# A change to a kernel

A Trainium2 kernel in raw Bass. Each change is traced through the code before it is run; then its result is given, and at the end why.

## The inputs

The reference program's inputs, by name, type and shape:

~~~text
x: float32 [6250, 512]
src: int32 [100000]
dst: int32 [100000]
L0_gnn_t_emb: float32 [256]
L0_gnn_W: float32 [512, 512]
L0_gnn_b: float32 [512]
L0_gnn_Wt: float32 [256, 512]
L0_gnn_bt: float32 [512]
L1_gnn_Wl1: float32 [512, 512]
L1_gnn_Wr1: float32 [512, 512]
L1_gnn_b1: float32 [512]
L1_gnn_Wl2: float32 [512, 512]
L1_gnn_Wr2: float32 [512, 512]
L1_gnn_b2: float32 [512]
~~~

## The kernel

This version passes the check below. Parts that the changes do not touch are left out, as marked.

~~~python
import concourse.bass as bass
from concourse import mybir
from contextlib import ExitStack
def gnn_resnorm(nc, x, src, dst, t_emb, w0, b0, wt, bt, wl1t, wr1t, b1, wl2t, wr2t, b2, out):
    fp32, f32r, bf16 = mybir.dt.float32, mybir.dt.float32r, mybir.dt.bfloat16
    i32, u16 = mybir.dt.int32, mybir.dt.uint16
    ALU, ACT = mybir.AluOpType, mybir.ActivationFunctionType
    N, D = x.shape
    E = src.shape[0]
    P = 128
    T = -(-N // P)
    TAIL = N - (T - 1) * P
    KD = D // P
    KE = t_emb.shape[0] // P
    EPS = 1e-5
    TILE_BITS = 63
    assert T + 1 <= TILE_BITS
    CH = 2
    GROUP = CH * P
    SLOTS = 8
    HR = 4
    PIECES = ((0, 344), (344, 680), (680, CH * D))
    NG = -(-(-(-E // GROUP)) // SLOTS) * SLOTS
    REAL = -(-E // GROUP)
    NBLK = NG // SLOTS
    FEW, MOST = (0, 4), (0, 1, 3, 4, 6, 7)
    SECTIONS = (((0, 29, FEW), (29, NBLK, MOST)), ((0, NBLK, MOST),), ((0, NBLK, MOST),))
    HIS = len(MOST)
    assert set(FEW) <= set(MOST)
    NC = NG * CH
    QC = 7
    CQ = NC // QC
    NW = NG // HR
    SB = -(-NG // P)
    PR = 3
    LEAD = 2
    FIN_LAG = 3
    DEV_LAG = FIN_LAG + 1
    NORM_LAG = DEV_LAG + 1
    STORE_LAG = NORM_LAG + 1
    assert STORE_LAG == FIN_LAG + 3
    ROOT_WINDOWS = 0.75 * NW
    ROOTS_DONE = 42
    assert ROOTS_DONE * SLOTS // HR > ROOT_WINDOWS + 2 * SLOTS // HR
    NL = 3
    EC = -(-E // P)
    HB = 34
    EPAD = NG * GROUP
    NB, BT = 7, T // 7
    assert EC % HB == 0 and NB * BT == T and EC // HB % 2 == 1
    assert CQ * QC == NC and CQ <= P and NG - REAL == 1 and NBLK % 2 == 1 and EPAD > P * EC
    ctx = ExitStack()
    with ctx:
        def sb(name, shape, dt, scope=ctx):
            return scope.enter_context(nc.sbuf_tensor(name, shape, dt))
        def pb(name, shape, dt):
            return ctx.enter_context(nc.psum_tensor(name, shape, dt))
        def sem(name):
            return ctx.enter_context(nc.semaphore(name))
        src_rows = nc.dram_tensor("src_rows", [NG, GROUP], i32, kind="Internal").ap()
        dst_rows = nc.dram_tensor("dst_rows", [NG, GROUP], i32, kind="Internal").ap()
        tables = [nc.dram_tensor(f"table{n}", [(T + 2) * P, D], fp32, kind="Internal").ap() for n in range(NL)]
        X = sb("X", [P, T, D], fp32)
        idx_tab = sb("idx_tab", [P, NC], fp32)
        dst_tab = sb("dst_tab", [P, NC + CH], fp32)
        tile_base = sb("tile_base", [P, T + 1], fp32)
        ended = sb("ended", [1, LEAD + 1 + SB * P], i32)
        rooted = sb("rooted", [1, 1 + P], i32)
        brow = sb("brow", [P, D], f32r)
# ... lines 70 to 80 left out
        unsorted = sb("unsorted", [1, 8], i32)
        idx_ring = sb("idx_ring", [P, 2 * SLOTS * CH], i32)
        early = ExitStack()
        dst_nat = sb("dst_nat", [P, EC], i32, early)
# ... lines 85 to 122 left out
        rooted_w = sb("rooted_w", [P, 2], fp32, mid)
        win_last = sb("win_last", [P, 1], fp32, mid)
        mid.close()
        hi = sb("hi", [P, HIS, CH, D], f32r)
        oh = sb("oh", [P, SLOTS, CH, P], f32r)
        oh_next = sb("oh_next", [P, CH, P], f32r)
        W = sb("W", [P, 2, KD, D], fp32)
        selfbuf = sb("selfbuf", [P, D], fp32)
        agg = sb("agg", [P, D], fp32)
        selfT = sb("selfT", [P, D], fp32)
        aggT = sb("aggT", [P, D], fp32)
        hbuf = sb("hbuf", [P, D], fp32)
        sort = ExitStack()
        sort_src = sb("sort_src", [P, EC], i32, sort)
        sort_dst = sb("sort_dst", [P, EC], i32, sort)
        sort_tile_i = sb("sort_tile_i", [P, EC], i32, sort)
        sort_tile = sb("sort_tile", [P, EC], fp32, sort)
        sort_skip = sb("sort_skip", [P, EC], fp32, sort)
        before = sb("before", [P, P], fp32, sort)
        not_before = sb("not_before", [P, P], fp32, sort)
        sort_oh = sb("sort_oh", [P, T], fp32, sort)
        sort_at = sb("sort_at", [P, 2, T], fp32, sort)
        place = sb("place", [P, 1], fp32, sort)
        place_i = sb("place_i", [P, 1], i32, sort)
        edge_val = sb("edge_val", [P, 2], i32, sort)
        sort.close()
        raw = sb("raw", [P, SLOTS, CH, D], fp32)
        sum_ps = pb("sum_ps", [P, 2 * D], fp32)
        aggT_ps = pb("aggT_ps", [P, D], fp32)
        selfT_ps = pb("selfT_ps", [P, D], fp32)
        prod_ps = pb("prod_ps", [P, PR * D], fp32)
        root_ps = pb("root_ps", [P, D], fp32)
        hist_ps = root_ps
        tmp_ps = [prod_ps[:, n * D:(n + 1) * D] for n in range(PR)] + [sum_ps[:, 0:D]]
        names = """edges_copied pad_made dst_loaded x_loaded consts_made oh_ready oh_used hist_done deg_made
            total_ps rows_loaded rows_cast src_ps dst_ps tabs_made loads_done bias_ps b0_made b0_all_ps b1_all_ps bias_made x_biased ended_made
            staged stage_stored0 stage_stored1 zero_stored wl_loaded wr_loaded chain rows_ready gathered hi_ready
            pe_done self_loaded sum_ready agg_ready aggT_done aggT_ready prod_ready prod_read next_made next_used
            selfT_done selfT_ready root_ready root_added root_taken
            mean_ready squares_made rstd_ready norm_ready x_stored h_stored h_ready x_reloaded idx_copied
            out_stored ended_ps slot_claimed x_tail_zero""".split()
        names += """order_read order_ps order_known sort_loaded sort_consts sort_oh_made sort_ranked sort_placed
            sort_counted sort_scattered sort_taken sort_read sort_made sort_done""".split()
        S = {n: sem(n) for n in names}
        slot_full = [sem(f"slot_full{n}") for n in range(SLOTS)]
        block = ctx.enter_context(nc.Block())
        X2 = X[:, :, :].rearrange("p t d -> p (t d)")
        lo = raw[:, :, :, :].bitcast(f32r)
        def tile_of_x(t1):
            return X2[:, bass.ds(t1 * D - D, D)]
        def column(per_node, t1):
            return per_node[:, bass.ds(t1 - 1, 1)]
        def product(t1):
            return prod_ps[:, bass.ds((t1 % PR) * D, D)]
        def sums_of(L, t1, cols=D):
            return sum_ps[:, bass.ds(((t1 + T * L) % 2) * D, cols)]
        def rounded(n):
            return hi[:, MOST.index(n), :, :]
        def sections(L):
            before = sum((last - first) * len(split) for layer in SECTIONS[:L] for first, last, split in layer)
            for first, last, split in SECTIONS[L]:
                yield first, last, split, before
                before += (last - first) * len(split)
        def ended_before(which, g, groups):
            return nc.values_load_multi_w_load_instructions(
                ended[0:1, bass.ds(g + LEAD, groups + 1)], engines=[which], min_val=0, max_val=T,
                skip_runtime_bounds_check_because="a count of the T tiles, made by a sum of T comparisons")[1]
        def rooted_before(which, b):
            return nc.values_load_multi_w_load_instructions(
                rooted[0:1, bass.ds(b * (SLOTS // HR), SLOTS // HR + 1)], engines=[which], min_val=0, max_val=T + 1,
                skip_runtime_bounds_check_because="held between 0 and T + 1 when it is made")[1]
        def lagged(t1, lag):
            return nc.s_assert_within(t1 - lag, 1, T, skip_runtime_bounds_check_because="the first tiles are left out")
        def each(eng, first, end, part, most=T):
            with eng.If(end > first):
                with eng.Fori(first & TILE_BITS, end) as t:
                    part(nc.s_assert_within(t + 1, 1, most, skip_runtime_bounds_check_because="a tile of the graph"))
                eng.nop()
        def load_columns(eng, buf, skip):
            for p0, p1 in ((0, P // 16 * 14), (P // 16 * 14, P - 1)):
                eng.dma_start(buf[p0:p1, :], dst[p0 * EC + skip:p1 * EC + skip].rearrange("(p c) -> p c", c=EC)
                              ).then_inc(S["dst_loaded"], 16)
            left = E - (P - 1) * EC - skip
            eng.dma_start(buf[P - 1:P, 0:left], dst[E - left:E].rearrange("(a c) -> a c", a=1)
                          ).then_inc(S["dst_loaded"], 16)
            eng.wait_ge(S["pad_made"], 1)
            eng.dma_start(buf[P - 1:P, left:EC], hpad[0:1, 0:EC - left]).then_inc(S["dst_loaded"], 16)
        @block.sync
        def _(sp):
            load_columns(sp, dst_nat, 0)
            full = E // GROUP * GROUP
            for rows, edges in ((src_rows, src), (dst_rows, dst)):
                flat = rows.rearrange("g e -> (g e)")
                sp.dma_start(flat[0:full].rearrange("(g e) -> g e", e=GROUP),
                             edges[0:full].rearrange("(g e) -> g e", e=GROUP)).then_inc(S["edges_copied"], 16)
# ... lines 218 to 222 left out
            for n in range(NL):
                for j in range(2):
                    sp.dma_start(tables[n][(T + j) * P:(T + j + 1) * P, :].rearrange("p (c e) -> p c e", e=P // 2),
                                 zeros[:, :].bitcast(fp32).unsqueeze(1).to_broadcast([P, 2 * D // P, P // 2])
                                 ).then_inc(S["zero_stored"], 16)
            sp.wait_ge(S["x_tail_zero"], 1)
            sp.dma_start(X[0:TAIL, T - 1, :], x[(T - 1) * P:N, :]).then_inc(S["x_loaded"], 16)
            for a in range(0, T - 1, 8):
# ... lines 231 to 234 left out
            with sp.If(sp.value_load(unsorted[0:1, 0:1], min_val=0, max_val=EPAD) > 0):
                for rows, buf in ((src_rows, sort_src), (dst_rows, sort_dst)):
                    flat = rows.rearrange("g e -> (g e)")
                    sp.dma_start(buf[:, :],
                                 flat[0:P * EC].rearrange("(p c) -> p c", p=P)).then_inc(S["sort_loaded"], 16)
                sp.wait_ge(S["sort_done"], 2)
            sp.nop()
            sp.wait_ge(S["hist_done"], 1)
            for rows, buf in ((dst_rows, drow_nat), (src_rows, src_nat)):
                flat = rows.rearrange("g e -> (g e)")
                sp.dma_start(buf[0:CQ, :, :],
                             flat.rearrange("(q p e) -> p q e", p=CQ, e=P)).then_inc(S["rows_loaded"], 16)
# ... lines 247 to 253 left out
            def load_weights(n, w, done):
                sp.dma_start(W[:, n, :, :], w.rearrange("(k p) d -> p k d", p=P)).then_inc(S[done], 16)
            sp.wait_ge(S["tabs_made"], 2)
            sp.wait_ge(S["bias_made"], 1)
            sp.wait_ge(S["stage_stored0"], 16 * 4)
            sp.wait_ge(S["stage_stored1"], 16 * 3)
            for L in range(NL):
                if L == 0:
# ... lines 262 to 271 left out
                def landed(blk, n):
                    fills = NBLK if n < SLOTS - 1 else NBLK - 1
                    sp.wait_ge(slot_full[n], blk * (16 * CH) + 16 * CH * (fills * L + 1))
                    sp.sem_inc(S["gathered"], 1)
                with sp.Fori(0, ROOTS_DONE) as blk:
                    for n in range(SLOTS):
                        landed(blk, n)
                if L == 1:
                    sp.wait_ge(S["root_ready"], T + 2)
                    load_weights(1, wr2t, "wr_loaded")
                with sp.Fori(ROOTS_DONE, NBLK - 1) as blk:
                    for n in range(SLOTS):
# ... lines 284 to 286 left out
                sp.wait_ge(S["pe_done"], NG * (L + 1))
                sp.sem_inc(S["gathered"], 1)
        @block.gpsimd
        def _(pool):
            nc.gpsimd.memset(hpad[0:1, :], -1).then_inc(S["pad_made"], 1)
            nc.gpsimd.memset(X[:, T - 1, :], 0.0).then_inc(S["x_tail_zero"], 1)
            nc.gpsimd.iota(iota_lo[:, :, :], [[1, P], [0, HB]], base=0, channel_multiplier=0,
                           allow_small_or_imprecise_dtypes=True)
            nc.gpsimd.memset(zeros[:, :], 0.0)
            nc.gpsimd.memset(ones[:, :], 1.0)
            nc.gpsimd.memset(ended[0:1, 0:LEAD + 1], 0)
            nc.gpsimd.memset(rooted[0:1, 0:1], 0)
            nc.gpsimd.memset(dst_tab[:, NC:NC + CH], -1.0)
            nc.gpsimd.iota(tile_base[:, :], [[P, T + 1]], base=0, channel_multiplier=0,
                           allow_small_or_imprecise_dtypes=True)
# ... lines 302 to 314 left out
            with pool.If(pool.value_load(unsorted[0:1, 0:1], min_val=0, max_val=EPAD) > 0):
# ... lines 316 to 320 left out
                with pool.Fori(0, EC) as c:
                    pool.wait_ge(S["sort_placed"], c + 1)
                    for k, rows in enumerate((src_rows, dst_rows)):
                        pool.sem_inc(S["sort_taken"], 1)
                        nc.gpsimd.indirect_dma_start(
                            out=rows.rearrange("g (e a) -> (g e) a", a=1),
                            out_offset=bass.IndirectOffsetOnAxis(ap=place_i[:, 0:1], axis=0),
                            in_=edge_val[:, k:k + 1], in_offset=None,
                            bounds_check=last_edge, oob_is_err=False).then_inc(S["sort_scattered"], 16)
                pool.wait_ge(S["sort_done"], 2)
            pool.nop()
            pool.wait_ge(S["zero_stored"], 16 * 2 * NL)
            for L in range(NL):
                if L == 0:
                    pool.wait_ge(S["stage_stored0"], 16 * 4)
                    pool.wait_ge(S["stage_stored1"], 16 * 3)
                elif L == 1:
                    pool.wait_ge(S["x_stored"], 16 * T)
                else:
                    pool.wait_ge(S["h_stored"], 16 * (T + DEV_LAG + 1))
                def gather(blk, half, groups):
                    pool.wait_ge(S["idx_copied"], blk + (NBLK * L + 1))
                    for n in range(groups):
                        pool.wait_ge(S["pe_done"], blk * SLOTS + (NG * L + n + 1))
                        pool.sem_inc(S["slot_claimed"], 1)
                        for j in range(CH):
                            at = (half * SLOTS + n) * CH + j
                            nc.gpsimd.indirect_dma_start(
                                out=raw[:, n, j, :], out_offset=None, in_=tables[L][:, :],
                                in_offset=bass.IndirectOffsetOnAxis(ap=idx_ring[:, at:at + 1], axis=0),
                            ).then_inc(slot_full[n], 16)
                first = L * NBLK % 2
                with pool.Fori(0, NBLK - 1, 2) as blk:
                    gather(blk, first, SLOTS)
                    gather(blk + 1, 1 - first, SLOTS)
                gather(NBLK - 1, first, SLOTS - 1)
        @block.vector
        def _(dve):
            v = nc.vector
            count = [0]
            def link(ins):
                count[0] += 1
                ins.then_inc(S["chain"], 1)
                dve.wait_ge(S["chain"], count[0])
            def split_bias(row, high, low):
                link(v.tensor_copy(high[0:2, :].bitcast(f32r), row[0:2, :]))
                link(v.tensor_tensor(low[0:2, :], row[0:2, :], high[0:2, :], ALU.subtract))
                link(v.tensor_scalar(high[0:2, :], high[0:2, :], ident[0:2, 0:1], None, ALU.mult))
                v.scalar_tensor_tensor(brow[0:2, :], low[0:2, :], ident[0:2, 1:2], high[0:2, :], ALU.mult,
                                       ALU.add).then_inc(S["bias_made"], 1)
            dve.sem_inc(S["prod_read"], PR)
            dve.sem_inc(S["mean_ready"], DEV_LAG)
            dve.sem_inc(S["rstd_ready"], NORM_LAG)
            dve.sem_inc(S["norm_ready"], STORE_LAG)
            dve.sem_inc(S["root_added"], FIN_LAG)
            dve.wait_ge(S["dst_loaded"], 16 * 8)
            v.tensor_scalar(dst_hi_i[:, :], dst_nat[:, :], 7, None, ALU.arith_shift_right)
            link(v.tensor_scalar(dst_lo_i[:, :], dst_nat[:, :], P - 1, None, ALU.bitwise_and))
            v.tensor_copy(dst_hi[:, :], dst_hi_i[:, :])
            v.tensor_scalar(next_hi_i[:, :], dst_next[:, :], 7, None, ALU.arith_shift_right)
            link(v.tensor_copy(dst_lo[:, :], dst_lo_i[:, :]))
            link(v.tensor_copy(next_hi[:, :], next_hi_i[:, :]))
            link(v.tensor_tensor(falls[:, :], dst_hi[:, :], next_hi[:, :], ALU.is_gt))
            v.scalar_tensor_tensor(falls[:, :], next_hi[:, :], 0.0, falls[:, :], ALU.is_ge, ALU.mult,
                                   accum_out=fall_sum[:, :]).then_inc(S["order_read"], 1)
            dve.wait_ge(S["consts_made"], 1)
            dve.wait_ge(S["order_ps"], 1)
            v.tensor_copy(unsorted[0:1, 0:1], aggT_ps[0:1, 0:1]).then_inc(S["order_known"], 1)
            def one_hots(b, half):
                dve.wait_ge(S["oh_used"], b + 1)
                lo_b = dst_lo[:, bass.ds(b * HB, HB)].unsqueeze(1).to_broadcast([P, P, HB])
                hi_b = dst_hi[:, bass.ds(b * HB, HB)].unsqueeze(1).to_broadcast([P, T, HB])
                v.tensor_tensor(oh_lo[:, half, :, :], iota_lo[:, :, :], lo_b, ALU.is_equal)
                v.tensor_tensor(oh_hi[:, half, :, :], iota_lo[:, 0:T, :], hi_b,
                                ALU.is_equal).then_inc(S["oh_ready"], 1)
            with dve.Fori(0, EC // HB - 1, 2) as b:
                one_hots(b, 0)
                one_hots(b + 1, 1)
            one_hots(EC // HB - 1, 0)
            dve.wait_ge(S["hist_done"], 1)
            dve.wait_ge(S["edges_copied"], 6 * 16)
            dve.wait_ge(S["consts_made"], 3)
# ... lines 403 to 408 left out
            dve.wait_ge(S["total_ps"], 1)
            link(v.tensor_copy(n_t[:, :], tmp_ps[0][:, 0:T]))
            link(v.tensor_tensor_scan(end_t[:, :], ones[:, 0:T], n_t[:, :], 0.0, ALU.mult, ALU.add))
            v.tensor_tensor(grp_f[:, 0, :], end_t[:, :], n_t[:, :], ALU.subtract)
            link(v.tensor_scalar(grp_f[:, 1, :], end_t[:, :], -1.0, None, ALU.add))
            dve.wait_ge(S["order_known"], 1)
            with dve.If(dve.value_load(unsorted[0:1, 0:1], min_val=0, max_val=EPAD) > 0):
# ... lines 416 to 425 left out
                with dve.Fori(0, EC) as c:
# ... lines 427 to 440 left out
                    dve.wait_ge(S["sort_read"], c * 3 + 3)
                    dve.sem_inc(S["sort_placed"], 1)
                    dve.wait_ge(S["sort_counted"], c + 1)
                    dve.wait_ge(S["sort_scattered"], (c + 1) * 32)
                dve.sem_inc(S["sort_done"], 1)
            dve.nop()
            link(v.tensor_copy(grp_i[:, 1, :], grp_f[:, 1, :]))
# ... lines 448 to 471 left out
            dve.wait_ge(S["b1_all_ps"], 1)
            v.tensor_copy(b1_all[:, :], sum_ps[:, D:2 * D])
            dve.wait_ge(S["ended_ps"], 1)
            v.tensor_copy(ended[0:1, LEAD + 1:LEAD + 1 + SB * P], hist_ps[0:1, 0:SB * P])
            v.tensor_copy(rooted[0:1, 1:1 + P], aggT_ps[0:1, 0:P])
            dve.wait_ge(S["src_ps"], 1)
            v.tensor_copy(idx_tab[:, 0:4 * CQ], tmp_ps[0][:, 0:4 * CQ])
            v.tensor_copy(idx_tab[:, 4 * CQ:NC], tmp_ps[1][:, 0:NC - 4 * CQ]).then_inc(S["tabs_made"], 1)
            dve.wait_ge(S["dst_ps"], 1)
            v.tensor_copy(dst_tab[:, 0:4 * CQ], tmp_ps[2][:, 0:4 * CQ])
            v.tensor_copy(dst_tab[:, 4 * CQ:NC], tmp_ps[3][:, 0:NC - 4 * CQ]).then_inc(S["tabs_made"], 1)
            dve.wait_ge(S["tabs_made"], 2)
            dve.wait_ge(S["b0_all_ps"], 1)
            for t in range(T):
                if t % BT == 0:
                    dve.wait_ge(S["staged"], t // BT + 1)
                v.tensor_tensor(X[:, t, :], selfT_ps[:, :], X[:, t, :], ALU.add).then_inc(S["x_biased"], 1)
            dve.wait_ge(S["x_biased"], T)
            dve.wait_ge(S["stage_stored0"], 16 * 4)
            dve.wait_ge(S["stage_stored1"], 16 * 3)
            def own_rows(L, r):
                with dve.If(r > 1):
                    prev = nc.s_assert_within(r - 1, 1, T, skip_runtime_bounds_check_because="round 1 is left out")
                    dve.wait_ge(S["root_ready"], r + (T + 1) * (L - 1))
                    if L == 1:
                        v.tensor_tensor(tile_of_x(prev), root_ps[:, :], b1_all[:, :],
                                        ALU.add).then_inc(S["root_added"], 1)
                    else:
                        v.tensor_tensor(tile_of_x(prev), root_ps[:, :], tile_of_x(prev),
                                        ALU.add).then_inc(S["root_added"], 1)
                dve.nop()
            def finish(L, t1):
                if L > 0:
                    dve.wait_ge(S["root_added"], t1 + (T * (L - 1) + FIN_LAG + 1))
                dve.wait_ge(S["prod_ready"], t1 + (T * L + FIN_LAG))
                if L == 1:
                    v.tensor_tensor(tile_of_x(t1), product(t1), tile_of_x(t1), ALU.add).then_inc(S["prod_read"], 1)
                    return
                v.scalar_tensor_tensor(tile_of_x(t1), product(t1), 1.0, tile_of_x(t1), ALU.mult, ALU.add,
                                       accum_out=column(sums, t1)).then_inc(S["prod_read"], 1)
                dve.wait_ge(S["prod_read"], t1 + (T * L + PR))
                v.tensor_scalar(column(sums, t1), column(sums, t1), -1.0 / D, None,
                                ALU.mult).then_inc(S["mean_ready"], 1)
            def norm(L, t1):
                ends = L // 2 * T
                dve.wait_ge(S["root_taken"], t1 + (ends + NORM_LAG))
                v.reciprocal(column(root, t1), column(root, t1)).then_inc(S["rstd_ready"], 1)
                dve.wait_ge(S["rstd_ready"], t1 + (ends + NORM_LAG))
                v.tensor_scalar(tile_of_x(t1), tile_of_x(t1), column(sums, t1), column(root, t1), ALU.add,
                                ALU.mult).then_inc(S["norm_ready"], 1)
            for L in range(NL):
                if L == 2:
                    dve.wait_ge(S["x_reloaded"], 16 * T)
                def one_hot(to, chunk, tile):
                    v_out = v.tensor_scalar(to, iota_row[:, :], tile_base[:, bass.ds(tile, 1)],
                                            dst_tab[:, bass.ds(chunk, 1)], ALU.add, ALU.is_equal)
                    return v_out
                def tile_end(g, t1):
                    dve.wait_ge(S["next_used"], t1 + T * L)
                    one_hot(oh_next[:, 0, :], g * CH, t1)
                    one_hot(oh_next[:, 1, :], g * CH + 1, t1).then_inc(S["next_made"], 1)
                    with dve.If(t1 > FIN_LAG):
                        finish(L, lagged(t1, FIN_LAG))
                    dve.nop()
                    if L != 1:
                        with dve.If(t1 > NORM_LAG):
                            norm(L, lagged(t1, NORM_LAG))
                        dve.nop()
                def one_hots(g, n, tile):
                    dve.wait_ge(S["pe_done"], g + (NG * L + 1))
                    for j in range(CH):
                        yield one_hot(oh[:, n, j, :], g * CH + j, tile)
                def part(n, cols):
                    rows, high, low = (of.rearrange("p c d -> p (c d)")[:, cols[0]:cols[1]]
                                       for of in (raw[:, n, :, :], rounded(n), lo[:, n, :, :]))
                    return v.tensor_tensor(low, rows, high.bitcast(fp32), ALU.subtract)
                def groups(b, first_block, split, hi_base):
                    ends = ended_before(mybir.EngineType.DVE, b * SLOTS, SLOTS)
                    if L > 0:
                        rounds = rooted_before(mybir.EngineType.DVE, b)
                    for n in range(SLOTS):
                        g = b * SLOTS + n
                        if L > 0 and n % HR == 0:
                            each(dve, rounds[n // HR], rounds[n // HR + 1], lambda r: own_rows(L, r), T + 1)
                        following = one_hots(g + 1, (n + 1) % SLOTS, ends[n + 1])
                        unsplit_next = (n + 1) % SLOTS not in split
                        if n in split:
                            k = split.index(n)
                            dve.wait_ge(S["hi_ready"], (b - first_block) * len(split) + (hi_base + k + 1))
                            part(n, PIECES[0])
                            next(following)
                            part(n, PIECES[1])
                            next(following)
                            part(n, PIECES[2]).then_inc(S["rows_ready"], 1 + unsplit_next)
                        else:
                            next(following)
                            last = next(following)
                            if unsplit_next:
                                last.then_inc(S["rows_ready"], 1)
                        each(dve, ends[n], ends[n + 1], lambda t1: tile_end(g, t1))
                for _ in one_hots(0, 0, 0):
                    pass
                for first_block, last_block, split, hi_base in sections(L):
                    with dve.Fori(first_block, last_block) as b:
                        groups(b, first_block, split, hi_base)
                for t1 in range(T - FIN_LAG + 1, T):
                    if L != 1:
                        norm(L, t1 - 2)
                    finish(L, t1)
                if L != 1:
                    norm(L, T - 2)
                    norm(L, T - 1)
                finish(L, T)
                if L != 1:
                    norm(L, T)
        @block.scalar
        def _(act):
            a = nc.scalar
            act.sem_inc(S["h_stored"], 16 * (DEV_LAG + 1))
            act.sem_inc(S["h_ready"], DEV_LAG)
            act.sem_inc(S["squares_made"], DEV_LAG)
            act.sem_inc(S["root_taken"], NORM_LAG)
            load_columns(act, dst_next, 1)
            act.wait_ge(S["consts_made"], 1)
# ... lines 596 to 598 left out
            act.wait_ge(S["x_loaded"], 16 * (1 + (T - 1) // 8))
            stored = (S["stage_stored0"], S["stage_stored1"])
            for b in range(NB):
                if b >= 2:
                    act.wait_ge(stored[b % 2], 16 * (b // 2))
                for k in range(BT):
                    t = b * BT + k
                    last = a.activation(stage[:, b % 2, k, :], X[:, t, :], ACT.Copy, scale=dinv[:, t:t + 1])
                last.then_inc(S["staged"], 1)
                act.wait_ge(S["staged"], b + 1)
                act.dma_start(tables[0][b * BT * P:(b + 1) * BT * P, :].rearrange("(t p) d -> p t d", p=P),
                              stage[:, b % 2, :, :]).then_inc(stored[b % 2], 16)
            act.wait_ge(S["tabs_made"], 1)
            def next_indices(to_half, of_block):
                a.activation(idx_ring[:, bass.ds(to_half * (SLOTS * CH), SLOTS * CH)],
                             idx_tab[:, bass.ds(of_block * (SLOTS * CH), SLOTS * CH)],
                             ACT.Copy).then_inc(S["idx_copied"], 1)
            for blk in range(2):
                next_indices(blk, blk)
            act.wait_ge(S["tabs_made"], 2)
            act.wait_ge(S["bias_made"], 1)
            act.wait_ge(S["stage_stored0"], 16 * 4)
            act.wait_ge(S["stage_stored1"], 16 * 3)
            def take_transposed(L, t1):
                act.wait_ge(S["aggT_done"], t1 + T * L)
                a.activation(aggT[:, :], aggT_ps[:, :], ACT.Copy).then_inc(S["aggT_ready"], 1)
            def tile_end(L, t1):
                scale = (dinv, rcnt, rcnt)[L]
                with act.If(t1 > 1):
                    take_transposed(L, lagged(t1, 1))
                act.nop()
                act.wait_ge(S["sum_ready"], t1 + T * L)
                a.activation(agg[:, :], sums_of(L, t1), ACT.Copy,
                             scale=scale[:, bass.ds(t1 - 1, 1)]).then_inc(S["agg_ready"], 1)
                if L == 0:
                    act.dma_start(selfbuf[:, :], tables[L][bass.ds(t1 * P, P), :]).then_inc(S["self_loaded"], 16)
                with act.If(t1 > DEV_LAG):
                    if L == 1:
                        store(L, lagged(t1, DEV_LAG))
                    else:
                        deviation(L, lagged(t1, DEV_LAG))
                act.nop()
                if L != 1:
                    with act.If(t1 > STORE_LAG):
                        store(L, lagged(t1, STORE_LAG))
                    act.nop()
            def own_rows(L, r):
                act.wait_ge(S["selfT_done"], r + (T + 2) * (L - 1))
                a.activation(selfT[:, :], selfT_ps[:, :], ACT.Copy).then_inc(S["selfT_ready"], 1)
                act.dma_start(selfbuf[:, :], tables[L][bass.ds(r * P, P), :]).then_inc(S["self_loaded"], 16)
            def deviation(L, t1):
                act.wait_ge(S["mean_ready"], t1 + (L // 2 * T + DEV_LAG))
                a.activation(hbuf[:, :], tile_of_x(t1), ACT.Square, bias=column(sums, t1),
                             accum_out=column(sqsum, t1)).then_inc(S["squares_made"], 1)
                act.wait_ge(S["squares_made"], t1 + (L // 2 * T + DEV_LAG))
                a.activation(column(root, t1), column(sqsum, t1), ACT.Sqrt, scale=1.0 / D,
                             bias=eps[:, 0:1]).then_inc(S["root_taken"], 1)
            def store(L, t1):
                if L == 1:
                    act.wait_ge(S["prod_read"], t1 + (T * L + PR))
                    act.wait_ge(S["h_stored"], (t1 + DEV_LAG) * 16)
                    a.activation(hbuf[:, :], tile_of_x(t1), ACT.Relu).then_inc(S["h_ready"], 1)
                    act.wait_ge(S["h_ready"], t1 + DEV_LAG)
                    act.dma_start(tables[2][bass.ds(t1 * P - P, P), :], hbuf[:, :]).then_inc(S["h_stored"], 16)
                    act.dma_start(tile_of_x(t1), tables[1][bass.ds(t1 * P - P, P), :]).then_inc(S["x_reloaded"], 16)
                    return
                act.wait_ge(S["norm_ready"], t1 + (L // 2 * T + STORE_LAG))
                if L == 0:
                    act.dma_start(tables[1][bass.ds(t1 * P - P, P), :], tile_of_x(t1)).then_inc(S["x_stored"], 16)
                else:
                    full = nc.s_assert_within(t1, 1, T - 1, skip_runtime_bounds_check_because="not the last tile")
                    act.dma_start(out[bass.ds(full * P - P, P), :], tile_of_x(full)).then_inc(S["out_stored"], 16)
            for L in range(NL):
                if L == 1:
                    act.wait_ge(S["x_stored"], 16 * T)
                    act.wait_ge(S["self_loaded"], 16 * (T + 1))
                elif L == 2:
                    act.wait_ge(S["h_stored"], 16 * (T + DEV_LAG + 1))
                    act.wait_ge(S["selfT_done"], T + 2)
                act.dma_start(selfbuf[:, :], tables[L][0:P, :]).then_inc(S["self_loaded"], 16)
                def groups(b, first_block, split, hi_base):
                    ends = ended_before(mybir.EngineType.Activation, b * SLOTS - LEAD, SLOTS)
                    if L > 0:
                        rounds = rooted_before(mybir.EngineType.Activation, b)
                    for n in range(SLOTS):
                        if L > 0 and n % HR == 0:
                            each(act, rounds[n // HR], rounds[n // HR + 1], lambda r: own_rows(L, r), T + 1)
                        if n in split:
                            act.wait_ge(S["gathered"], b * SLOTS + (NG * L + n + 1))
                            a.activation(rounded(n), raw[:, n, :, :], ACT.Copy).then_inc(S["hi_ready"], 1)
                        each(act, ends[n], ends[n + 1], lambda t1: tile_end(L, t1))
                    act.wait_ge(S["gathered"], b * SLOTS + (NG * L + SLOTS))
                    next_indices((b + L) % 2, (b + 2) % NBLK)
                for first_block, last_block, split, hi_base in sections(L):
                    with act.Fori(first_block, last_block) as b:
                        groups(b, first_block, split, hi_base)
                ends = ended_before(mybir.EngineType.Activation, NG - LEAD, LEAD)
                for n in range(LEAD):
                    each(act, ends[n], ends[n + 1], lambda t1: tile_end(L, t1))
                take_transposed(L, T)
                if L == 1:
                    for t1 in range(T - FIN_LAG, T + 1):
                        store(L, t1)
                else:
                    for t1 in range(T - FIN_LAG, T):
                        deviation(L, t1)
                        store(L, t1 - 2)
                    store(L, T - 2)
                    store(L, T - 1)
                    deviation(L, T)
                    if L == 0:
                        store(L, T)
            act.wait_ge(S["norm_ready"], 2 * T + STORE_LAG)
            act.dma_start(out[(T - 1) * P:N, :], X[0:TAIL, T - 1, :]).then_inc(S["out_stored"], 16)
            act.wait_ge(S["out_stored"], 16 * T)
            act.wait_ge(S["self_loaded"], 16 * ((T + 1) + 2 * (T + 2)))
        @block.tensor
        def _(pe):
            mm = nc.tensor.matmul
            def clear(bank, cols):
                return mm(bank[:, 0:cols], zeros[:, :], zeros[:, 0:1].to_broadcast([P, cols]), start=True, stop=False,
                          skip_group_check=True)
            pe.sem_inc(S["oh_used"], 2)
            pe.sem_inc(S["root_added"], 1)
            pe.sem_inc(S["root_ready"], 1)
            pe.sem_inc(S["pe_done"], SLOTS)
            pe.sem_inc(S["next_used"], 1)
            pe.sem_inc(S["prod_ready"], FIN_LAG)
            pe.wait_ge(S["consts_made"], 2)
            pe.wait_ge(S["order_read"], 1)
            mm(aggT_ps[0:1, 0:1], fall_sum[:, :], ones[:, 0:1], start=True, stop=True).then_inc(S["order_ps"], 1)
            clear(hist_ps, T)
            def count(b, half):
                pe.wait_ge(S["oh_ready"], b + 1)
                for c in range(HB):
                    last = mm(hist_ps[:, 0:T], oh_lo[:, half, :, c], oh_hi[:, half, :, c], start=False, stop=False,
                              skip_group_check=True)
                last.then_inc(S["oh_used"], 1)
# ... lines 737 to 742 left out
            pe.wait_ge(S["deg_made"], 1)
            mm(tmp_ps[0][:, 0:T], ones[:, :], cnt[:, :], start=True, stop=True).then_inc(S["total_ps"], 1)
            pe.wait_ge(S["order_known"], 1)
            with pe.If(pe.value_load(unsorted[0:1, 0:1], min_val=0, max_val=EPAD) > 0):
# ... lines 747 to 758 left out
            mm(selfT_ps[0:2, :], ones[0:2, 0:2], bin_row[0:2, :], start=False, stop=True).then_inc(S["bias_ps"], 1)
            mm(sum_ps[:, D:2 * D], ones[0:1, :], b1_row[0:1, :], start=True, stop=True).then_inc(S["b1_all_ps"], 1)
            pe.wait_ge(S["b0_made"], 1)
            mm(selfT_ps[:, :], ones[0:1, :], bin_row[0:1, :], start=True, stop=True).then_inc(S["b0_all_ps"], 1)
            pe.wait_ge(S["ended_made"], 1)
            for q in range(SB):
                nc.tensor.transpose(hist_ps[0:1, q * P:(q + 1) * P], ended_s[:, q:q + 1], ident[:, :])
            nc.tensor.transpose(aggT_ps[0:1, 0:P], rooted_w[:, 0:1], ident[:, :]).then_inc(S["ended_ps"], 1)
            pe.wait_ge(S["rows_cast"], 1)
            for rows, banks, done in ((src_f, tmp_ps[0:2], "src_ps"), (drow_f, tmp_ps[2:4], "dst_ps")):
                for q in range(QC):
                    last = nc.tensor.transpose(banks[q // 4][:, q % 4 * CQ:(q % 4 + 1) * CQ], rows[0:CQ, q, :],
                                               ident[0:CQ, 0:CQ])
                last.then_inc(S[done], 1)
            pe.wait_ge(S["tabs_made"], 2)
            def tile_end(L, n, split, t1):
                tile = t1 + T * L
                if L == 0:
                    pe.wait_ge(S["self_loaded"], t1 * 16)
                    mm(sums_of(L, t1), ident[:, :], selfbuf[:, :], start=False, stop=True,
                       skip_group_check=True).then_inc(S["sum_ready"], 1)
                else:
                    mm(sums_of(L, t1, 1), zeros[:, :], zeros[:, 0:1], start=False, stop=True,
                       skip_group_check=True).then_inc(S["sum_ready"], 1)
                pe.wait_ge(S["next_made"], tile)
                add_rows(sums_of(L, t1 + 1), oh_next, n, split, True).then_inc(S["next_used"], 1)
                with pe.If(t1 > 1):
                    weigh(L, lagged(t1, 1))
                pe.nop()
                pe.wait_ge(S["agg_ready"], tile)
                for k in range(KD):
                    last = nc.tensor.transpose(aggT_ps[:, k * P:(k + 1) * P], agg[:, k * P:(k + 1) * P], ident[:, :])
                last.then_inc(S["aggT_done"], 1)
            def weigh(L, t1):
                pe.wait_ge(S["wl_loaded"], 16 * (L + 1))
                pe.wait_ge(S["prod_read"], t1 + T * L)
                pe.wait_ge(S["aggT_ready"], t1 + T * L)
                by_weights(product(t1), aggT, 0, S["prod_ready"], True)
            def add_rows(bank, of, n, split, fresh):
                halves = (raw[:, n, :, :],)
                if n in split:
                    halves = (rounded(n), lo[:, n, :, :])
                else:
                    of = of.bitcast(fp32)
                for half in halves:
                    for j in range(CH):
                        last = mm(bank, of[:, j, :], half[:, j, :], start=fresh, stop=False, skip_group_check=True)
                        fresh = False
                return last
            def by_weights(out_ps, xT, n, done, open_bank):
                for k in range(KD):
                    last = mm(out_ps, xT[:, k * P:(k + 1) * P], W[:, n, k, :], start=(open_bank and k == 0),
                              stop=(k == KD - 1))
                last.then_inc(done, 1)
            def own_rows(L, r):
                pe.wait_ge(S["root_added"], r + (T * (L - 1) + FIN_LAG))
                pe.wait_ge(S["selfT_ready"], r + (T + 1) * (L - 1))
                if L == 2:
                    mm(root_ps[:, :], ones[0:2, :].bitcast(f32r), brow[0:2, :], start=True, stop=False)
                by_weights(root_ps[:, :], selfT, 1, S["root_ready"], L == 1)
                pe.wait_ge(S["self_loaded"], (r + (T + 1 + (T + 2) * (L - 1) + 1)) * 16)
                transpose_own()
            def transpose_own():
                for k in range(KD):
                    last = nc.tensor.transpose(selfT_ps[:, k * P:(k + 1) * P], selfbuf[:, k * P:(k + 1) * P],
                                               ident[:, :])
                last.then_inc(S["selfT_done"], 1)
            clear(sums_of(0, 1), D)
            for L in range(NL):
                if L == 0:
                    pe.wait_ge(S["bias_made"], 1)
                else:
                    pe.wait_ge(S["wr_loaded"], 16 * L)
                    pe.wait_ge(S["self_loaded"], (T + 1 + (T + 2) * (L - 1) + 1) * 16)
                    transpose_own()
                def groups(b, split):
                    ends = ended_before(mybir.EngineType.PE, b * SLOTS, SLOTS)
                    if L > 0:
                        rounds = rooted_before(mybir.EngineType.PE, b)
                    for n in range(SLOTS):
                        g = b * SLOTS + n
                        if L > 0 and n % HR == 0:
                            each(pe, rounds[n // HR], rounds[n // HR + 1], lambda r: own_rows(L, r), T + 1)
                        pe.wait_ge(S["rows_ready"], g + (NG * L + 1))
                        if n not in split:
                            pe.wait_ge(S["gathered"], g + (NG * L + 1))
                        with pe.If(ends[n + 1] > ends[n]):
                            add_rows(sums_of(L, ends[n] + 1), oh[:, n, :, :], n, split, False)
                            with pe.Fori(ends[n] & TILE_BITS, ends[n + 1]) as t:
                                tile_end(L, n, split, nc.s_assert_within(
                                    t + 1, 1, T, skip_runtime_bounds_check_because="a tile of the graph"))
                            mm(sums_of(L, ends[n + 1] + 1, 1), zeros[:, :], zeros[:, 0:1], start=False, stop=False,
                               skip_group_check=True).then_inc(S["pe_done"], 1)
                        with pe.Else():
                            add_rows(sums_of(L, ends[n] + 1), oh[:, n, :, :], n, split,
                                     False).then_inc(S["pe_done"], 1)
                        pe.nop()
# ... lines 856 to 859 left out
_INS = ['x', 'src', 'dst', 'L0_gnn_t_emb', 'L0_gnn_W', 'L0_gnn_b', 'L0_gnn_Wt', 'L0_gnn_bt', 'L1_gnn_Wl1', 'L1_gnn_Wr1',
        'L1_gnn_b1', 'L1_gnn_Wl2', 'L1_gnn_Wr2', 'L1_gnn_b2']
_TRANSPOSED = ('L1_gnn_Wl1', 'L1_gnn_Wr1', 'L1_gnn_Wl2', 'L1_gnn_Wr2')
def build(nc, arrays):
    args = [nc.dram_tensor(f"in_{n}", arrays[f"in_{n}"].shape, mybir.dt.from_np(arrays[f"in_{n}"].dtype),
                           kind="ExternalInput").ap() for n in _INS]
    out = nc.dram_tensor("out_0", arrays["in_x"].shape, mybir.dt.float32, kind="ExternalOutput").ap()
    gnn_resnorm(nc, *args, out)
def kernel(**inputs):
    import numpy as np
    import concourse.bacc as bacc
    from concourse.bass_utils import run_bass_kernel_spmd
    nc = bacc.Bacc("TRN2", target_bir_lowering=False, num_devices=1)
    arrays = {}
    for n in _INS:
        w = np.asarray(inputs[n])
        arrays[f"in_{n}"] = np.ascontiguousarray(w.T if n in _TRANSPOSED else w)
    build(nc, arrays)
    return run_bass_kernel_spmd(nc, [arrays], core_ids=[0]).results[0]["out_0"]
~~~

## The check

Each version is built for the chip and then run in the instruction-level simulator with its race detector on. The run must end, and the outputs must be finite and agree with the reference within bounds. A version can fail by a data race, a semaphore race, a deadlock, NaN or inf, wrong values, a read of memory that it has not written, or a refusal by the build. The simulator fills memory that was never written with NaN and refuses most reads of bytes that still belong to an earlier tile.

## Change 1, to the kernel above

~~~diff
--- before.py
+++ after.py
@@ -19,7 +19,6 @@
     GROUP = CH * P
     SLOTS = 8
     HR = 4
-    PIECES = ((0, 344), (344, 680), (680, CH * D))
     NG = -(-(-(-E // GROUP)) // SLOTS) * SLOTS
     REAL = -(-E // GROUP)
     NBLK = NG // SLOTS
@@ -32,7 +31,7 @@
     CQ = NC // QC
     NW = NG // HR
     SB = -(-NG // P)
-    PR = 3
+    PR = 2
     LEAD = 2
     FIN_LAG = 3
     DEV_LAG = FIN_LAG + 1
@@ -150,17 +149,18 @@
         sum_ps = pb("sum_ps", [P, 2 * D], fp32)
         aggT_ps = pb("aggT_ps", [P, D], fp32)
         selfT_ps = pb("selfT_ps", [P, D], fp32)
+        high_ps = pb("high_ps", [P, D], fp32)
         prod_ps = pb("prod_ps", [P, PR * D], fp32)
         root_ps = pb("root_ps", [P, D], fp32)
         hist_ps = root_ps
-        tmp_ps = [prod_ps[:, n * D:(n + 1) * D] for n in range(PR)] + [sum_ps[:, 0:D]]
+        tmp_ps = [prod_ps[:, n * D:(n + 1) * D] for n in range(PR)] + [high_ps, sum_ps[:, 0:D]]
         names = """edges_copied pad_made dst_loaded x_loaded consts_made oh_ready oh_used hist_done deg_made
             total_ps rows_loaded rows_cast src_ps dst_ps tabs_made loads_done bias_ps b0_made b0_all_ps b1_all_ps bias_made x_biased ended_made
-            staged stage_stored0 stage_stored1 zero_stored wl_loaded wr_loaded chain rows_ready gathered hi_ready
+            staged stage_stored0 stage_stored1 zero_stored wl_loaded wr_loaded chain rows_ready gathered
             pe_done self_loaded sum_ready agg_ready aggT_done aggT_ready prod_ready prod_read next_made next_used
             selfT_done selfT_ready root_ready root_added root_taken
             mean_ready squares_made rstd_ready norm_ready x_stored h_stored h_ready x_reloaded idx_copied
-            out_stored ended_ps slot_claimed x_tail_zero""".split()
+            out_stored ended_ps slot_claimed x_tail_zero high_shown low_made""".split()
         names += """order_read order_ps order_known sort_loaded sort_consts sort_oh_made sort_ranked sort_placed
             sort_counted sort_scattered sort_taken sort_read sort_made sort_done""".split()
         S = {n: sem(n) for n in names}
@@ -369,6 +369,7 @@
                 v.scalar_tensor_tensor(brow[0:2, :], low[0:2, :], ident[0:2, 1:2], high[0:2, :], ALU.mult,
                                        ALU.add).then_inc(S["bias_made"], 1)
             dve.sem_inc(S["prod_read"], PR)
+            dve.sem_inc(S["low_made"], 1)
             dve.sem_inc(S["mean_ready"], DEV_LAG)
             dve.sem_inc(S["rstd_ready"], NORM_LAG)
             dve.sem_inc(S["norm_ready"], STORE_LAG)
@@ -541,10 +542,9 @@
                     dve.wait_ge(S["pe_done"], g + (NG * L + 1))
                     for j in range(CH):
                         yield one_hot(oh[:, n, j, :], g * CH + j, tile)
-                def part(n, cols):
-                    rows, high, low = (of.rearrange("p c d -> p (c d)")[:, cols[0]:cols[1]]
-                                       for of in (raw[:, n, :, :], rounded(n), lo[:, n, :, :]))
-                    return v.tensor_tensor(low, rows, high.bitcast(fp32), ALU.subtract)
+                def low_part(n, j, splits):
+                    dve.wait_ge(S["high_shown"], splits * CH + (j + 1))
+                    return v.tensor_tensor(lo[:, n, j, :], raw[:, n, j, :], high_ps[:, :], ALU.subtract)
                 def groups(b, first_block, split, hi_base):
                     ends = ended_before(mybir.EngineType.DVE, b * SLOTS, SLOTS)
                     if L > 0:
@@ -556,13 +556,11 @@
                         following = one_hots(g + 1, (n + 1) % SLOTS, ends[n + 1])
                         unsplit_next = (n + 1) % SLOTS not in split
                         if n in split:
-                            k = split.index(n)
-                            dve.wait_ge(S["hi_ready"], (b - first_block) * len(split) + (hi_base + k + 1))
-                            part(n, PIECES[0])
+                            splits = (b - first_block) * len(split) + (hi_base + split.index(n))
+                            low_part(n, 0, splits).then_inc(S["low_made"], 1)
                             next(following)
-                            part(n, PIECES[1])
-                            next(following)
-                            part(n, PIECES[2]).then_inc(S["rows_ready"], 1 + unsplit_next)
+                            low_part(n, 1, splits).then_inc(S["low_made"], 1)
+                            next(following).then_inc(S["rows_ready"], 1 + unsplit_next)
                         else:
                             next(following)
                             last = next(following)
@@ -676,6 +674,9 @@
                     act.wait_ge(S["h_stored"], 16 * (T + DEV_LAG + 1))
                     act.wait_ge(S["selfT_done"], T + 2)
                 act.dma_start(selfbuf[:, :], tables[L][0:P, :]).then_inc(S["self_loaded"], 16)
+                def show_high(n, j, splits):
+                    act.wait_ge(S["low_made"], splits * CH + (j + 1))
+                    a.activation(high_ps[:, :].bitcast(f32r), raw[:, n, j, :], ACT.Copy).then_inc(S["high_shown"], 1)
                 def groups(b, first_block, split, hi_base):
                     ends = ended_before(mybir.EngineType.Activation, b * SLOTS - LEAD, SLOTS)
                     if L > 0:
@@ -685,7 +686,10 @@
                             each(act, rounds[n // HR], rounds[n // HR + 1], lambda r: own_rows(L, r), T + 1)
                         if n in split:
                             act.wait_ge(S["gathered"], b * SLOTS + (NG * L + n + 1))
-                            a.activation(rounded(n), raw[:, n, :, :], ACT.Copy).then_inc(S["hi_ready"], 1)
+                            splits = (b - first_block) * len(split) + (hi_base + split.index(n))
+                            show_high(n, 0, splits)
+                            a.activation(rounded(n), raw[:, n, :, :], ACT.Copy)
+                            show_high(n, 1, splits)
                         each(act, ends[n], ends[n + 1], lambda t1: tile_end(L, t1))
                     act.wait_ge(S["gathered"], b * SLOTS + (NG * L + SLOTS))
                     next_indices((b + L) % 2, (b + 2) % NBLK)
~~~

### Trace

1. The diff, hunk by hunk.
 - `PIECES` goes.
 - `PR` goes from 3 to 2, so `prod_ps` shrinks and the counts built from `PR` change.
 - `high_ps` [P, D] is added in PSUM, and `tmp_ps` becomes two `prod_ps` slices, `high_ps` and `sum_ps[:, 0:D]`.
 - Semaphore `hi_ready` is removed; `high_shown` and `low_made` are added.
 - DVE gives `low_made` a start of 1.
 - `part` becomes `low_part`, which reads `raw` and `high_ps` and writes `lo`.
 - The DVE group body calls it once for each chunk j.
 - ACT gains `show_high`, and the split group body becomes show 0, `rounded(n)`, show 1.

2. PSUM space. `PIECES` cut `CH * D` near 344 and 680, so D is about 512 and one [P, D] fp32 buffer is one 2 KiB bank. Before: sum 2, aggT 1, selfT 1, prod 3, root 1, which is 8. After: 2 + 1 + 1 + 1 (high) + 2 + 1 = 8. The PSUM still fits.

3. `tmp_ps`. It still has four entries, so `tmp_ps[2:4]` is now `high_ps` and `sum_ps[:, 0:D]`, and `banks[q // 4][:, ...]` slices the handle like a view. DVE copies them into `dst_tab` and raises `tabs_made` to 2. ACT runs `act.wait_ge(S["tabs_made"], 2)` before any `show_high`, so the early use of `high_ps` is over. Uses in the sort branch are left out of the text.

4. `PR` = 2 in the products. `product(t1)` takes bank t1 % 2. DVE starts `prod_read` at 2, and `weigh` waits for `prod_read >= t1 + T * L`. At t1 = 1 and 2 in layer 0 the start value suffices. At t1 = 3 one real read is needed, that of tile 1, which used bank 1, the bank tile 3 takes. Between layers: tile 1 of layer 1 waits for T + 1 = 2 + (T - 1), so T - 1 reads are done; only tile T of layer 0 may be unread, in bank T % 2. `NB * BT == T` with `BT = T // 7` leaves T's parity open. If T is odd, tile 1 of the next layer and tile T share bank 1. Does the new layer's `weigh` come after the read? It comes in PE's `tile_end` for t1 = 2, which waits for `next_made` of layer L + 1; DVE raises that only after its epilogue `finish(L, T)` was issued earlier on the same queue. `finish` reads the bank as a DVE instruction, and the DVE queue is strict FIFO, so `next_made` from a later DVE instruction follows it. The bank is safe.

 The mean's wait, `prod_read >= t1 + T*L + PR`, counts exactly t1 reads of layer L, still right with 2.

5. Can the deeper dependence on products stall? `finish(L, t1 - 3)` on DVE reads product t1 - 3, while PE's `tile_end(t1)` weighs t1 - 1. With two banks, weighing t1 - 1 needs `prod_read` of t1 - 3. DVE does that in its own `tile_end(t1)` after `next_made`, waiting only for `prod_ready` of t1 - 3, which PE gave at tile t1 - 2. PE waits for DVE and DVE for an older PE step, so no cycle arises.

6. New handshake, counted. `splits` is (block trips × len(split)) + `hi_base` + k, the same on both engines; the first is 0.
 - ACT: show 0 waits `low_made >= 1` (the start value), writes `high_ps`, `high_shown` = 1.
 - DVE: `low_part(n, 0)` waits `high_shown >= 1`, writes `lo`, `low_made` = 2.
 - ACT: show 1 waits `low_made >= 2`, `high_shown` = 2. DVE: j = 1 waits 2, `low_made` = 3.
 - Second split group: splits = 1, show 0 waits 3, DVE waits 3. A middle trip with splits = 100 waits 201 and 202 on both sides.
 - At the last split m, `low_made` ends at 2m + 3 and nothing waits beyond it.
 The counts agree, and each write of `high_ps` follows the previous read.

7. Does ACT, now tied to DVE, deadlock through PE? ACT's `tile_end` runs `LEAD` = 2 groups after DVE's. To pass group g + 2, ACT needs `low_part(g+2, 0)` from DVE. DVE before that passed `tile_end(g, t1)`, which waits `next_used >= t1`, the PE step of tile t1 - 1 given before PE's wait for `agg_ready`. A block count above `ROOTS_DONE` = 42 with T at most 62 gives several groups to a tile on average, so ends seldom crowd into three groups. No cycle is visible for ordinary spacing.

8. Operand rules. ACT writes `high_ps` as a 4-byte dtype, which the Trainium skill's PSUM page allows. DVE's subtract has one PSUM input, `high_ps`, and one SBUF input, within the limit of one PSUM tensor input. Nothing here is refused on the printed lines.

9. `rounded(n)` has lost its increment. PE reads it after `rows_ready`, raised by DVE after `low_part(n, 1)`, which waited for show 1's increment. ACT queues are strict FIFO, and show 1 follows the rounding, so its completion covers the rounded write. PE's read is ordered. The old content of `rounded(n)` is guarded through `gathered`, whose slot refill waits for `pe_done`.

10. What about the reads of `raw`? `lo = raw[:, :, :, :].bitcast(f32r)` makes `lo` and `raw` the same bytes. ACT issues `show_high(n, 0, splits)`, then `a.activation(rounded(n), raw[:, n, :, :], ACT.Copy)`, which reads both chunks, including `raw[:, n, 0, :]`. DVE's `low_part(n, 0)` writes `lo[:, n, 0, :]`, those very bytes, after `high_shown >= splits * CH + 1`. That increment comes from show 0, before the rounding. Does any wait hold DVE until the rounding has read chunk 0? The only others ahead of it are `pe_done` for the one-hots and those in `tile_end`; none is raised by that activation, which carries no increment. Removed `hi_ready` was precisely that order: it fired when the rounding ended, before `part` wrote.

11. At the first split, n = 0 and splits = 0: show 0 ends, `high_shown` = 1, and DVE begins to overwrite chunk 0 in place while ACT starts about 2 × 512 elements with chunk 0 first. A read on ACT and a write on DVE of the same SBUF bytes go unordered. Chunk 1 differs: its write waits for show 1, after the rounding, so it is ordered. Where DVE wins, `rounded` holds the rounded remainder instead of the high part, so values can go wrong too.

12. Ranking. The unordered pair on `raw[:, n, 0, :]` exists at every split group, from the first block of layer 0, whatever the timing. Wrong values would follow from it and be seen only at the end. Space, counts and PE's order close. The forecast is a data race in the first split group between ACT's rounding read and DVE's in-place subtract.

Verdict before the run: it fails with a data race (chance of passing: 4 in 100).

### Result

The version failed with a data race.

~~~text
RaceCondition: Single-core race (core 0)
WRITE(raw) without proper synchronization with prior op READ(raw) which is Activation instruction #66, but this WRITE is only synchronized with Activation instructions through #65.
Prior Instruction I-5356 : ACT Activation out=[dt.float32r@hi_set:[[6144, 128], [1, 1024]]] in=[dt.float32@raw_set:[[8192, 128], [1, 1024]], 0, 1, 0] func=ActivationFunctionType.Copy 
Current Instruction I-1405 : DVE TensorTensor wait:S[high_shown]>=R[DVE_tmp_1402] out=[dt.float32r@raw_set:[[8192, 128], [1, 512]]] in=[dt.float32@raw_set:[[8192, 128], [1, 512]], dt.float32@high_ps_set:[[512, 128], [1, 512]]] op=AluOpType.subtract  update:S[low_made]++1
~~~

## Trying a fix

Step 10 found this fault: Activation #66 is the 1024-element `rounded(n)` read, #65 is `show_high(n, 0, splits)`, and the 512-element subtract waits only for #65's `high_shown`. The repair must put the rounding before that increment; issuing it before both shows is enough.

~~~diff
--- before.py
+++ after.py
@@ -688,6 +688,6 @@
                             act.wait_ge(S["gathered"], b * SLOTS + (NG * L + n + 1))
                             splits = (b - first_block) * len(split) + (hi_base + split.index(n))
+                            a.activation(rounded(n), raw[:, n, :, :], ACT.Copy)
                             show_high(n, 0, splits)
-                            a.activation(rounded(n), raw[:, n, :, :], ACT.Copy)
                             show_high(n, 1, splits)
                         each(act, ends[n], ends[n + 1], lambda t1: tile_end(L, t1))
~~~

ACT now reads both chunks for `rounded(n)` before show 0, so `high_shown` covers that read ahead of either subtract, and show 1 still covers the rounded write for PE. No count or PSUM space changes. The remaining risk is the new wait of ACT on DVE: tiles ending within two groups of each other, perhaps a short last tile, could deadlock through `norm` or `finish`. About eight groups fall to a tile on average, so a pass is likely. Chance of passing: 85 in 100.

The patched version passed the check.

The run confirms that the order was missing; it is not a chip run, and the check shows nothing of one. The patch cures the fault and gives up the overlap of DVE's first subtract with the rounding. It holds back slightly more than the bytes need: rounding chunk 0 ahead of show 0 would do. The "must" above is too strict as well: an increment on the rounding that DVE waits for before its first subtract would also order the two. The feared deadlock did not occur on this input.

## Why change 1 failed

The rule comes from the Trainium skill's overview: engines run in parallel and are ordered only by semaphores. In the kernel before the change the rounding itself raised `hi_ready`, and `part` waited for it before it wrote in place. A chip has the hazard too: where DVE gets ahead, `rounded` takes the rounded remainder in place of the high part. Which engine wins there is not run.

The trace in hindsight. The verdict and its ground held; steps 10 and 11 decided it. Two lists of waits were too short. Step 5 says `finish` is "waiting only for `prod_ready`", yet with L > 0 it first waits for `root_added`; step 10 leaves out the `root_ready` wait of DVE's `own_rows`. The rounding raises neither semaphore.

Step 7 closed on a guess, "seldom crowd into three groups", and left out `norm`. In layers 0 and 2, `norm` in DVE's `tile_end(t1)` needs `root_taken` from ACT's `tile_end` of tile t1 - 1. That one stands two groups late, behind the shows of its group. Two tiles ending in adjacent groups could therefore make ACT and DVE wait on each other, where the slot two groups after the first tile's end is split. The patched version keeps this order and passed, so the test's edges do not bring it about; other edges are not run.

Step 3 left the sort branch open, its lines being left out. Wrong values, which step 11 derives from the race, lose their cause in the patched version.

To carry over. When a wait on one instruction's increment is replaced by a wait on another's, list every read and write the old increment covered. For each write over bytes that another engine reads, under whatever name, check that some increment the writer waits for comes after the last read of those bytes. For each read of bytes that another engine writes, check the same against that write.
